# A change to a kernel

A Trainium2 kernel in Tile. Each change is traced through the code before it is run; then its result is given, and at the end why.

## The inputs

From the reference program:

~~~python
kernel_name = 'mk_gnn_resnorm_d2_gnn_r16_2f83c0'
~~~

The reference program's inputs, by name, type and shape:

~~~text
x: float32 [2500, 128]
src: int32 [82500]
dst: int32 [82500]
edge_attr_100: float32 [82500, 100]
edge_weight: float32 [82500]
L0_gnn_mlp_w1: float32 [6, 100, 128]
L0_gnn_mlp_b1: float32 [6, 128]
L0_gnn_mlp_w2: float32 [6, 128, 128]
L0_gnn_mlp_b2: float32 [6, 128]
L0_gnn_conv_w1: float32 [6, 128, 128]
L0_gnn_conv_w2: float32 [6, 128, 128]
L0_gnn_conv_b2: float32 [6, 128]
L0_gnn_lin_w: float32 [6, 128, 128]
L0_gnn_lin_b: float32 [6, 128]
L1_gnn_W1: float32 [3, 128, 128]
L1_gnn_b1: float32 [3, 128]
L1_gnn_W2: float32 [3, 128, 128]
L1_gnn_b2: float32 [3, 128]
L1_gnn_eps: float32 [3]
~~~

## The kernel

This version passes the check below. Parts that the changes do not touch are left out, as marked.

~~~python
import math
from contextlib import ExitStack
import numpy as np
import concourse.bass as bass
import concourse.tile as tile
from concourse import mybir
F32 = mybir.dt.float32
F16 = mybir.dt.float16
F8 = mybir.dt.float8e4
I32 = mybir.dt.int32
AF = mybir.ActivationFunctionType
OP = mybir.AluOpType
AX = mybir.AxisListType
PSUM = bass.MemoryType.PSUM
DRAM = bass.MemoryType.DRAM
N, E, D, G = 2500, 82500, 128, 100
L0, L1 = 6, 3
W = 125
NB = N // W
NE = 645
NTL = 68
NSP = 14
NW = NB + NSP
NG = 5
CAP = 128
R = 104
NS = NB * NW * 128
MAGIC = 1.5 * 2 ** 23
SLACK = 640
CUTOFF = 10.0
EAS, W1S, W2S, XS, H1S = 2.0 ** 13, 2.0 ** 8, 64.0, 4.0, 16.0
EA_MAX, PRE_MAX = 8.0, 44.0
def groups_of_pair(d):
    def buckets(w, q):
        return [(w, 4 * q + j) for j in range(4)]
    def spills(w, m):
        return [(w, NB + m + j) for j in range(4)]
    e = d + 1
    mix = [(d, NB + 12), (d, NB + 13), (e, NB), (e, NB + 1)]
    return [buckets(d, 0), spills(d, 0), buckets(d, 1), buckets(d, 2), spills(d, 4), buckets(d, 3), spills(d, 8),
            buckets(d, 4), mix, buckets(e, 0), spills(e, 2), buckets(e, 1), buckets(e, 2), spills(e, 6),
            buckets(e, 3), spills(e, 10), buckets(e, 4)]
GROUPS = [g for d in range(0, NB, 2) for g in groups_of_pair(d)]
NP = len(GROUPS)
CHUNKS = [list(range(c, min(NP, c + 3))) for c in range(0, NP, 3)]
NC = len(CHUNKS)
LATER = [p for c in [0, 1, 3, 4, 2] + list(range(5, NC)) for p in CHUNKS[c]]
TILES = [x for g in GROUPS for x in g]
AT = {x: o for o, x in enumerate(TILES)}
def is_spill(p):
    return GROUPS[p][0][1] >= NB
SPILLS = [p for p in range(NP) if is_spill(p)]
TURNED = {p for i, p in enumerate(SPILLS) if i % 2 == 0}
def t_groups(c):
    return [p for p in CHUNKS[c] if not is_spill(p)]
def st_len(c):
    return 512 * len(t_groups(c)) + 4 * W * len(CHUNKS[c])
# ... lines 58 to 73 left out
LO, HI = spill_ranges()
BLOCKS = {(d, m): [s for s in range(NB) if LO[d, s] <= m < HI[d, s]] for d in range(NB) for m in range(NSP)}
SPW = max(len(b) for b in BLOCKS.values()) * W + 3
def source_end(d, k):
    return W * (BLOCKS[d, k - NB][-1] + 1)
REST = 128
SEQ = [(p, b) for p in range(9) for b in range(5)] + [(REST, b) for b in range(5)]
SEQ += [(p, b) for p in range(9, 128) for b in range(5)]
def edges_of(x):
    p, b = x
    if p == REST:
        return 127
    return min(128, E - p * NE - 128 * b)
def bound(d):
    x = (d + 1) * (E // NB) + SLACK
    return max([50] + [i + 1 for i, (p, b) in enumerate(SEQ) if p < REST and p * NE + 128 * b < x])
def tables():
    t = np.stack([LO, HI]).reshape(1, 2, NB * NB) * 128.0
    return np.broadcast_to(t, (128, 2, NB * NB)).astype(np.float32).reshape(128, 2 * NB * NB)
def spread():
    e = np.arange(128 * NE)
    return (e + (NW * 128 - E // NB) * np.minimum(e // (E // NB), NB - 1)).astype(np.float32).reshape(128, NE)
def tile_bases():
    t = [W * k if k < NB else W * BLOCKS[d, k - NB][0] for d, k in TILES]
    return np.broadcast_to(np.array(t, np.float32), (128, len(t))).copy()
def adjacency_steps():
    ready = []
    for d in range(NB):
        for q in range(NG):
            need = [AT[d, 4 * q + 3]]
            need += [AT[d, NB + m] for m in range(NSP) if any(s // 4 == q for s in BLOCKS[d, m])]
            ready.append((max(need) // 4, d, q))
    steps, last = {}, -1
    for p, d, q in sorted(ready):
        last = max(p, last + 1)
        steps[last] = (d, q)
    return steps
ADJ = adjacency_steps()
LAG = 2
AHEAD, RATE, BACK = 12, 5, 1
PR = 6
def ring_sizes():
    used = {dq: p + LAG for p, dq in ADJ.items()}
    spl = [x for x in TILES if x[1] >= NB]
    sp = tr = 0
    for i, (d, k) in enumerate(spl):
        last = max([used[d, s // 4] for s in BLOCKS[d, k - NB]] + [AT[d, k] // 4 + 5])
        sp = max(sp, sum(1 for x in spl[i:] if AT[x] // 4 <= last))
    bg = [p for p in range(NP) if not is_spill(p)]
    for i, p in enumerate(bg):
        d, k = GROUPS[p][0]
        tr = max(tr, sum(1 for x in bg[i:] if x <= used[d, k // 4]))
    return sp, tr
SPT = 4 * max(sum(q in TURNED for q in range(p, p + PR)) for p in range(NP))
RING_SP, RING_TR = ring_sizes()
class Net:
    def __init__(self, ctx, tc, a, out):
        self.ctx, self.tc, self.nc, self.a, self.out = ctx, tc, tc.nc, a, out
        self.layers = L0
        self.dram = ctx.enter_context(tc.tile_pool(name="dram", bufs=1, space=DRAM))
        self.consts = ctx.enter_context(tc.tile_pool(name="consts", bufs=1))
    def ap(self, t, offset, dims):
        return bass.AP(tensor=t.tensor, offset=t.offset + offset, ap=[list(d) for d in dims])
    def const_tiles(self):
        nc, c = self.nc, self.consts
        ij = c.tile([128, 128], F32, name="ij")
        nc.gpsimd.iota(ij, pattern=[[1, 128]], base=0, channel_multiplier=-1,
                       allow_small_or_imprecise_dtypes=True)
        self.identf = c.tile([128, 128], F32, name="identf")
        nc.vector.tensor_scalar(self.identf, ij, 0.0, None, op0=OP.is_equal)
        self.ident = c.tile([128, 128], F16, name="ident")
        nc.vector.tensor_scalar(self.ident, ij, 0.0, None, op0=OP.is_equal)
        self.upper = c.tile([128, 128], F32, name="upper")
        nc.vector.tensor_scalar(self.upper, ij, 0.0, None, op0=OP.is_gt)
        self.onesf = c.tile([128, 128], F32, name="onesf")
        nc.vector.memset(self.onesf, 1.0)
        self.cols = c.tile([128, NB], F32, name="cols")
        nc.gpsimd.iota(self.cols, pattern=[[1, NB]], base=0, channel_multiplier=0,
                       allow_small_or_imprecise_dtypes=True)
        self.cols16 = c.tile([128, SPW], F16, name="cols16")
        nc.gpsimd.iota(self.cols16, pattern=[[1, SPW]], base=1, channel_multiplier=0,
                       allow_small_or_imprecise_dtypes=True)
        self.flags = c.tile([128, 32], F32, name="flags")
        nc.vector.memset(self.flags, 0.0)
        self.n_flags = 0
    def flag(self):
        self.n_flags += 1
        return self.flags[:, self.n_flags - 1:self.n_flags]
    def clear_rows(self):
        n = NSP * R
        for d in range(NB):
            self.nc.sync.dma_start(self.ap(self.rows, (d * NW + NB) * 128 * R, [[n, 128], [1, n]]), self.zero)
    def load_flat(self, eng, t, x):
        eng.dma_start(t[:112], self.ap(x, 0, [[NE, 112], [1, NE]]))
        eng.dma_start(t[112:127], self.ap(x, 112 * NE, [[NE, 15], [1, NE]]))
        eng.dma_start(t[127:128, :E - 127 * NE], self.ap(x, 127 * NE, [[NE, 1], [1, E - 127 * NE]]))
    def load_rows(self, pool, x, dt, name):
        nc = self.nc
        t = pool.tile([128, 6, 128], dt, name=name)
        nc.vector.memset(t[:, 5, :], 0)
        nc.sync.dma_start(t[:, :5, :], self.ap(x, 0, [[128, 128], [128 * 128, 5], [1, 128]]))
        nc.sync.dma_start(t[:4, 5, :], self.ap(x, 640 * 128, [[128, 4], [1, 128]]))
        nc.sync.dma_start(t[4:5, 5, :NTL], self.ap(x, 644 * 128, [[128, 1], [1, NTL]]))
        return t
    def cosine(self, ang, ln, hpi):
        nc, V = self.nc, self.nc.vector
        V.tensor_scalar(ang, ln, 0.0, CUTOFF, op0=OP.max, op1=OP.min)
        nc.scalar.activation(ang, ang, AF.Sin, bias=hpi, scale=-math.pi / CUTOFF)
        V.tensor_scalar(ang, ang, 1.0, 0.5, op0=OP.add, op1=OP.mult)
        V.scalar_tensor_tensor(ang, ln, CUTOFF, ang, op0=OP.is_le, op1=OP.mult)
        V.scalar_tensor_tensor(ang, ln, 0.0, ang, op0=OP.is_ge, op1=OP.mult)
    def prep(self):
        nc, tc, a, ctx = self.nc, self.tc, self.a, self.ctx
        V = nc.vector
        self.first = ExitStack()
        mp = self.first.enter_context(tc.tile_pool(name="slots", bufs=1, side="right"))
        self.posq = mp.tile([128, NE], I32, name="posq")
        self.meta = mp.tile([128, NE, 3], F32, name="meta")
        self.er = [mp.tile([128, 5, R], F32, name=f"er{i}") for i in range(4)]
        self.rows = self.dram.tile([NS, R], F32, name="rows")
        self.scattered, self.scatters = 0, []
        self.early = ExitStack()
        pre = self.early.enter_context(tc.tile_pool(name="pre", bufs=1))
        self.zero = pre.tile([128, NSP * R], F32, name="zero")
        n1 = E - 127 * NE
        src_i = pre.tile([128, NE], I32, name="src_i")
        dst_i = pre.tile([128, NE], I32, name="dst_i")
        ln = pre.tile([128, NE], F32, name="ln")
        V.memset(dst_i[96:, n1:], N - 1)
        V.memset(src_i[96:, n1:], NB * W + W // 2)
        V.memset(ln[96:, n1:], 0.0)
        self.load_flat(nc.sync, dst_i, a["dst"])
        self.load_flat(nc.scalar, src_i, a["src"])
        self.load_flat(nc.sync, ln, a["edge_weight"])
        tabs = pre.tile([128, 2, NB * NB], F32, name="tabs")
        nc.sync.dma_start(tabs.rearrange("p a d -> p (a d)"), a["tables"])
        even = pre.tile([128, NE], F32, name="even")
        nc.sync.dma_start(even, a["spread"])
        self.const_tiles()
        nc.gpsimd.memset(self.zero, 0.0)
        self.load_weights(pre)
        for k in range(4):
            V.memset(self.er[k][:, :, G:G + 1], 1.0)
        self.clear_rows()
        with tc.tile_pool(name="prep", bufs=1, space=PSUM) as pp:
            self._slots(pre, pp, src_i, dst_i, ln, tabs, even)
        for k in range(2):
            self.load_edges(k)
        for _ in range(20):
            self.scatter_chunk()
    def _slots(self, pre, pp, src_i, dst_i, ln, tabs, even):
        nc, V, P = self.nc, self.nc.vector, self.nc.gpsimd
        nn = NB * NB
        def flat(name, dt=F32):
            return pre.tile([128, NE], dt, name=name)
        def wide(name):
            t = pp.tile([128, 2, 512], F32, name=name)
            return t, t.rearrange("p a b -> p (a b)")[:, :NE]
        parts = ((0, 512), (512, NE))
        ang, cut = flat("ang"), flat("cut")
        hpi = pre.tile([128, 1], F32, name="hpi")
# ... lines 235 to 244 left out
        V.tensor_scalar(db, tmp, MAGIC, MAGIC, op0=OP.add, op1=OP.subtract)
# ... lines 246 to 248 left out
        V.tensor_scalar(sb, tmp2, MAGIC, MAGIC, op0=OP.add, op1=OP.subtract)
        V.scalar_tensor_tensor(key, rel, 32.0, sb, op0=OP.mult, op1=OP.add)
        ind = pre.tile([128, NB, NE], F16, name="ind")
        tall = pre.tile([128, NB], F32, name="tall")
        tot = pre.tile([128, NB], F32, name="tot")
        for s in range(NB):
            V.tensor_scalar(ind[:, s, :], sb, float(s), None, op0=OP.is_equal)
            junk = pre.tile([128, NE], F16, name="junka", bufs=2)
            nc.scalar.activation(junk, ind[:, s, :], AF.Copy, accum_out=tall[:, s:s + 1])
            junk = pre.tile([128, NE], F16, name="junkv", bufs=2)
# ... lines 259 to 264 left out
        here = pre.tile([128, 3, NB], F32, name="here")
# ... lines 266 to 272 left out
        def dview(r):
            return here[:, r, :, None].to_broadcast([128, NB, NB])
        def cells(name):
            t = pre.tile([128, NB, NB], F32, name=name)
            return t, t.rearrange("p d s -> p (d s)")
        hp, hflat = cells("hp")
        h2, _ = cells("h2")
        V.tensor_tensor(h2, dview(0), tot[:, None, :].to_broadcast([128, NB, NB]), op=OP.mult)
        V.tensor_tensor(tot, tall, tot, op=OP.subtract)
        V.tensor_tensor(hp, dview(1), tot[:, None, :].to_broadcast([128, NB, NB]), op=OP.mult)
        V.tensor_tensor(hp, hp, h2, op=OP.add)
        cnt = pp.tile([128, 512], F32, name="cnt")
        pfx = pp.tile([128, 512], F32, name="pfx")
# ... lines 286 to 288 left out
        init = pre.tile([128, NB], F32, name="init")
        V.tensor_tensor(h2, pview, dview(0), op=OP.mult)
        V.tensor_reduce(init, h2.rearrange("p d s -> p s d"), axis=AX.X, op=OP.add)
        V.tensor_scalar(init, init, 2047.0, None, op0=OP.min)
        f_span, f_dist, f_over, f_range, f_cross, f_few = (self.flag() for _ in range(6))
        f_order = self.flag()
        junk = pre.tile([128, NE], F16, name="junka", bufs=2)
# ... lines 296 to 307 left out
        gap = pre.tile([128, NB, 1], F32, name="gap")
        half = NB // 2
        lut = pre.tile([128, 2, NB], F32, name="lut")
        diag = pre.tile([128, 2, NB, 128], F16, name="diag")
        _, prank = wide("prank")
        _, pspill = wide("pspill")
        _, pdiff = wide("pdiff")
        full = float(NSP * 128)
        def spills():
# ... lines 317 to 319 left out
            yield lambda: V.tensor_reduce(f_over, gap.rearrange("p d o -> p (d o)"), axis=AX.X, op=OP.min)
            yield lambda: V.tensor_tensor(top[:, :, half:], top[:, :, half:], gap.to_broadcast([128, NB, half]), op=OP.add)
            yield lambda: V.tensor_tensor(offf, topf, overf, op=OP.subtract)
            for r in range(2):
# ... lines 324 to 333 left out
        def marks():
            for s in range(NB):
                for r in range(2):
                    nc.scalar.activation(diag[:, r, s, :], self.ident, AF.Copy, scale=lut[:, r, s:s + 1])
        for f in spills():
            f()
        bad = pre.tile([128, 2], F32, name="bad")
        pos = flat("pos")
        place = [(r, s) for s in range(NB) for r in range(2)]
        for s in range(NB):
            scan = pre.tile([128, NE], F16, name="scan", bufs=4)
            own = pre.tile([128, NE], F16, name="own", bufs=4)
# ... lines 346 to 351 left out
            if s == 12:
# ... lines 353 to 356 left out
                pb = pp.tile([128, 512], F32, name="cnt")
# ... lines 358 to 381 left out
        V.tensor_tensor(pos, pos, tmp, op=OP.add)
        self.to_columns(pp, pos, self.posq, V.tensor_copy)
    def to_columns(self, pp, t, out, copy):
        nc = self.nc
        p = pp.tile([128, 2, 512], F32, name="pspill")
        for b in range(5):
            nc.tensor.transpose(p[:, b // 4, (b % 4) * 128:(b % 4 + 1) * 128], t[:, b * 128:(b + 1) * 128], self.identf)
        o = out[:, :640].rearrange("i (p b) -> i b p", b=5)
        copy(o[:, :4, :], p[:, 0, :].rearrange("i (b p) -> i b p", b=4))
        copy(o[:, 4, :], p[:, 1, :128])
        copy(out[:, 640:NE], t[:, 640:NE])
    def load_weights(self, p):
        nc, c, a = self.nc, self.consts, self.a
        self.w1 = c.tile([G + 1, 2, L0, D], F16, name="w1")
        self.w2 = c.tile([128, 2, L0, D], F16, name="w2")
        self.b2 = c.tile([128, L0, D], F16, name="b2")
        self.cl = [c.tile([128, 3, D], F32, name=f"cl{i}") for i in range(2)]
        self.cb = c.tile([128, 2, L0], F32, name="cb")
        self.hT = c.tile([128, N], F32, name="hT")
        self.w1f = p.tile([G + 1, L0, D], F32, name="w1f")
        self.w2f = p.tile([128, L0, D], F32, name="w2f")
        self.b2f = p.tile([2, L0, D], F32, name="b2f")
        self.bc = p.tile([L0, 2, D], F32, name="bc")
        self.xr = [p.tile([W, 4, D], F32, name=f"xr{b}") for b in range(NG)]
# ... lines 406 to 415 left out
    def load_nodes(self, l):
        for k, n in enumerate(("c1", "c2", "lw")):
            self.nc.sync.dma_start(self.cl[l % 2][:, k], self.a[n][l])
    def weights(self):
        nc, c, V = self.nc, self.consts, self.nc.vector
        w1f, w2f, b2f, bc = self.w1f, self.w2f, self.b2f, self.bc
        self.ones16 = c.tile([128, 128], F16, name="ones16")
        V.memset(self.ones16, 1.0)
        self.zero = c.tile([16, 4 * W], F16, name="zero")
        V.memset(self.zero, 0.0)
        with self.tc.tile_pool(name="wl", bufs=1) as p, self.tc.tile_pool(name="wp", bufs=1, space=PSUM) as pp:
            for b in range(NG):
                t = pp.tile([128, 512], F32, name="px", bufs=2)
# ... lines 429 to 431 left out
            tb = pp.tile([128, 2, L0], F32, name="tb")
# ... lines 433 to 435 left out
            aw = p.tile([G + 1, L0, D], F32, name="aw")
            nc.scalar.activation(aw, w1f, AF.Abs)
            co = p.tile([128, 128], F32, name="co")
# ... lines 439 to 441 left out
            sw = pp.tile([128, 2, 512], F32, name="sw")
# ... lines 443 to 452 left out
            hi = p.tile([2, L0, D], F16, name="b2h")
            V.tensor_scalar(hi, b2f, W2S, None, op0=OP.mult)
            V.scalar_tensor_tensor(b2f, b2f, W2S, hi, op0=OP.mult, op1=OP.subtract)
            h1 = p.tile([2, L0, D], F32, name="b2d")
            V.tensor_tensor(h1, hi, b2f, op=OP.subtract)
            V.scalar_tensor_tensor(self.b2[:2], h1, self.identf[:2, 0:1], b2f, op0=OP.mult, op1=OP.add)
    def bank(self, kind, shape=None, dt=F32):
        tags = self.banks[kind]
        n = self.turn.get(tags, 0)
        self.turn[tags] = n + 1
        return self.ps.tile(shape or [128, 512], dt, name=f"ps_{tags[n % len(tags)]}", tag=tags[n % len(tags)])
    def open_main(self):
        nc, tc, c, ctx, V = self.nc, self.tc, self.consts, self.ctx, self.nc.vector
        self.C = c.tile([128, 4 * NP], F32, name="C")
        self.idx = c.tile([128, NB * NSP], I32, name="idx")
        self.xtab = [self.dram.tile([N, D], F32, name=f"xtab{i}") for i in range(2)]
        self.eaD = self.dram.tile([NP, 104, 1024], F16, name="eaD")
        self.STD = self.dram.tile([NC, 128, max(st_len(c) for c in range(NC))], F8, name="STD")
        self.AD = self.dram.tile([NB, 128, NB * W], F16, name="AD")
        nc.scalar.preload_act_table_set("natural_log_exp_and_others")
        self.half = c.tile([128, 1], F32, name="half")
        V.memset(self.half, 0.5)
        self.edge = ExitStack()
        self.st = self.edge.enter_context(tc.tile_pool(name="stream", bufs=2))
        self.wk = self.edge.enter_context(tc.tile_pool(name="work", bufs=2))
        self.p0 = self.first.enter_context(tc.tile_pool(name="first", bufs=2, side="right"))
        self.bases = self.p0.tile([128, 4 * NP], F32, name="bases", bufs=1)
        nc.scalar.dma_start(self.bases, self.a["bases"])
        self.ps = self.edge.enter_context(tc.tile_pool(name="ps", bufs=1, space=PSUM))
        self.turn = {}
        self.banks = {"pre": ("b0",), "w": ("b2",), "g": ("b4",), "nd": ("b5",), "agg": ("b6",), "rows": ("b1",), "tp": ("b7", "b3")}
        self.groups = [(l, p) for l in range(self.layers) for p in (LATER if l else range(NP))]
        self.info = {}
        self.xs = {}
        self.xready = set()
        self.later = {}
    def make_x(self, l, b):
        nc, V = self.nc, self.nc.vector
        p = self.bank("nd")
        for j in range(4):
# ... lines 493 to 495 left out
        x32 = self.wk.tile([W, 4, D], F32, name="x32", bufs=1)
        x32f = x32.rearrange("p j f -> p (j f)")
        nc.scalar.activation(x32f, p[:W], AF.Copy, scale=XS)
        xh = self.wk.tile([W, 4 * D], F16, name=f"xh{b}")
        xl = self.wk.tile([W, 4 * D], F16, name=f"xl{b}")
        V.tensor_copy(xh, x32f)
        V.tensor_tensor(xl, x32f, xh, op=OP.subtract)
# ... lines 503 to 510 left out
        p, _ = SEQ[5 * k]
# ... lines 512 to 521 left out
    def scatter_chunk(self):
# ... lines 523 to 530 left out
        i = nc.gpsimd.indirect_dma_start(
            out=self.rows, out_offset=bass.IndirectOffsetOnAxis(ap=self.posq[:n, o + b:o + b + 1], axis=0),
            in_=er[:n, b, :], in_offset=None)
        tc.declare_no_dep(i.ins, group="rows", reason="slots are unique, and a window is read once its edges are in")
        tc.add_to_no_dep_group("rows", i.ins)
        self.scatters.append(i.ins)
    def prep_load(self, c):
# ... lines 538 to 540 left out
        rw = self.p0.tile([128, 12, R], F32, name="rw", bufs=2)
        for j, p in enumerate(CHUNKS[c]):
            g = GROUPS[p]
            for i, n in ((0, 4),) if g[0][0] == g[3][0] else ((0, 2), (2, 2)):
# ... lines 545 to 550 left out
                for x in self.scatters[bound(g[i][0]) - BACK:bound(g[i][0])]:
                    self.tc.add_manual_dep(ld.ins, x.name, mybir.DependencyInfo(mybir.DependencyClass.Sync, mybir.DependencyReason.DATA), reason="edges of the window")
        self.rw[c] = rw
    def prep_cols(self, c):
        nc, V = self.nc, self.nc.vector
        rw = self.rw[c]
        n = 4 * len(CHUNKS[c])
        o = 4 * CHUNKS[c][0]
        lo = self.p0.tile([128, 2, 12], F32, name="loc", bufs=3)
        dl = self.dloc[c] = self.p0.tile([128, 12], F16, name="dloc", bufs=3)
# ... lines 561 to 563 left out
        while a < n:
            d = TILES[o + a][0]
            b = a
            while b < n and TILES[o + b][0] == d:
                b += 1
            V.tensor_scalar(dl[:, a:b], rw[:, a:b, G + 2], EAS, float(-W * d), op0=OP.mult, op1=OP.add)
            a = b
        for j, p in enumerate(CHUNKS[c]):
            if is_spill(p):
                m = self.spill_at[p]
                V.tensor_scalar(lo[:, 1, :4], rw[:, 4 * j:4 * j + 4, G + 1], EAS, -1.0, op0=OP.mult, op1=OP.add)
                V.tensor_scalar(self.idx[:, m:m + 4], lo[:, 1, :4], 0.0, float(self.end_of(p) - 1), op0=OP.max, op1=OP.min)
        self.loc[c] = lo
        self.ew[c] = self.st.tile([104, 3, 2, 512], F16, name="ew", bufs=3)
        self.ST[c] = self.st.tile([128, self.stw], F8, name="ST", bufs=6)
    def views(self, l, p):
        c = p // 3
        ST = self.ST[l * NC + c]
        tg = t_groups(c)
        s0 = 512 * len(tg) + 4 * W * (p % 3)
        S = ST[:, s0:s0 + 4 * W].rearrange("p (k n) -> p k n", k=4)
        if is_spill(p):
            return None, S
        i = tg.index(p)
        return ST[:, 512 * i:512 * i + 512].rearrange("p (k n) -> p k n", k=4), S
    def prep_rows(self, p):
        nc = self.nc
        c, j = divmod(p, 3)
        if j == 0:
            self.prep_cols(c)
        t = self.bank("rows")
        for i in range(4):
            nc.tensor.transpose(t[:104, i * 128:(i + 1) * 128], self.rw[c][:, 4 * j + i, :], self.identf)
        self.pt[p] = t
    def prep_high(self, p):
        c, j = divmod(p, 3)
        self.nc.scalar.activation(self.ew[c][:, j, 0, :], self.pt[p][:104], AF.Copy, scale=EAS)
    def prep_low(self, p):
        c, j = divmod(p, 3)
        ew, t = self.ew[c], self.pt.pop(p)
        self.nc.vector.scalar_tensor_tensor(ew[:, j, 1, :], t[:104], EAS, ew[:, j, 0, :], op0=OP.mult, op1=OP.subtract)
        n = len(CHUNKS[c])
        if j == n - 1:
            self.nc.sync.dma_start(self.ap(self.eaD, 3 * c * 104 * 1024, [[1024, 104], [104 * 1024, n], [1, 1024]]),
                                   ew[:, :n].rearrange("p a b c -> p a (b c)"))
    def prep_marks(self, p):
        V = self.nc.vector
        c, j = divmod(p, 3)
        lo = self.loc[c]
        _, S = self.views(0, p)
        V.tensor_tensor(S, self.cols16[:, None, :W].to_broadcast([128, 4, W]),
                        self.dloc[c][:, 4 * j:4 * j + 4, None].to_broadcast([128, 4, W]), op=OP.is_equal, saturate=False)
        if not is_spill(p):
            self.tr[p] = self.p0.tile([128, 4, 128], F16, name="tr", bufs=RING_TR)
        for i, (d, k) in enumerate(GROUPS[p]):
            if k < NB:
                r, n = self.tr[p][:, i, :], 128
            else:
                self.sp[d, k] = self.p0.tile([128, SPW], F16, name="sp", bufs=RING_SP)
                n = W * len(BLOCKS[d, k - NB]) + 3
                r = self.sp[d, k][:, :n]
            V.tensor_scalar(r, self.cols16[:, :n], lo[:, 0, 4 * j + i:4 * j + i + 1], None, op0=OP.is_equal)
    def turn_buckets(self, p):
        nc = self.nc
        T, _ = self.views(0, p)
        t = self.bank("tp", [128, 4, 128], F16)
        for i in range(4):
            nc.tensor.transpose(t[:, i, :], self.tr[p][:, i, :], self.ident)
        return lambda: nc.scalar.activation(T, t, AF.Copy, saturate=False)
    def turn_spill(self, d, k):
        nc = self.nc
        n = len(BLOCKS[d, k - NB])
        t = self.bank("tp", [128, 8, 128], F16)
        for b in range(n):
            nc.tensor.transpose(t[:, b, :], self.sp[d, k][:, b * W:b * W + 128], self.ident)
        self.spT[d, k] = self.p0.tile([128, 7, 128], F8, name="spT", bufs=SPT)
        return lambda: nc.scalar.activation(self.spT[d, k][:, :n], t[:, :n], AF.Copy, saturate=False)
    def turns(self, p):
        if 0 <= p < NP and not is_spill(p):
            yield self.turn_buckets(p)
        for j in range(4):
            if p - j in TURNED:
                yield self.turn_spill(*GROUPS[p - j][j])
    def store_marks(self, p):
        c = p // 3
        if p == CHUNKS[c][-1]:
            self.nc.sync.dma_start(self.STD[c][:, :st_len(c)], self.ST[c][:, :st_len(c)])
    def prep_pairs(self, p):
        if p in ADJ:
            self.adjacency(*ADJ[p])
    def adjacency(self, d, q):
        nc = self.nc
        p = self.bank("tp")
        for b in range(4):
            s = 4 * q + b
            o = AT[d, s]
            mm = [(self.tr[o // 4][:, b, :], o)]
            for m in range(LO[d, s], HI[d, s]):
                x = (s - BLOCKS[d, m][0]) * W
                mm.append((self.sp[d, NB + m][:, x:x + 128], AT[d, NB + m]))
            for i, (t, o) in enumerate(mm):
                nc.tensor.matmul(p[:, b * W:(b + 1) * W], t, self.views(0, o // 4)[1][:, o % 4, :],
                                 start=(i == 0), stop=(i == len(mm) - 1))
        def store():
            st = self.p0.tile([128, 4 * W], F16, name="ast", bufs=2)
            nc.scalar.activation(st, p[:, :4 * W], AF.Copy)
            nc.sync.dma_start(self.ap(self.AD, d * 128 * NB * W + q * 4 * W, [[NB * W, 128], [1, 4 * W]]), st)
        self.held.append(store)
    def load_chunk(self, l, c):
        nc = self.nc
        n = len(CHUNKS[c])
        ew = self.st.tile([104, 3, 2, 512], F16, name="ew", bufs=3)
        nc.sync.dma_start(ew[:, :n].rearrange("p a b c -> p a (b c)"),
                          self.ap(self.eaD, 3 * c * 104 * 1024, [[1024, 104], [104 * 1024, n], [1, 1024]]))
        ST = self.st.tile([128, self.stw], F8, name="ST", bufs=6)
        nc.sync.dma_start(ST[:, :st_len(c)], self.STD[c][:, :st_len(c)])
        self.ew[l * NC + c], self.ST[l * NC + c] = ew, ST
    def end_of(self, p):
        return max(source_end(d, k) for d, k in GROUPS[p])
    def sG(self, t):
        l, p = self.groups[t]
        if not is_spill(p) or (l == 0 and p in TURNED):
            return
        nc = self.nc
        G4 = self.wk.tile([128, 4, D], F32, name="G", bufs=4)
        for i in range(4):
            m = self.spill_at[p] + i
            nc.gpsimd.indirect_dma_start(
                out=G4[:, i, :], out_offset=None, in_=self.xtab[l % 2][:self.end_of(p), :],
                in_offset=bass.IndirectOffsetOnAxis(ap=self.idx[:, m:m + 1], axis=0))
        self.info[t]["G"] = G4
    def sA(self, t):
        nc = self.nc
        l, g = self.groups[t]
        ew = self.ew[l * NC + g // 3]
        p = self.bank("pre")
        for i, (a, b) in enumerate(((0, 0), (0, 1), (1, 0))):
            nc.tensor.matmul(p, self.w1[:, a, l, :], ew[:G + 1, g % 3, b, :], start=(i == 0), stop=(i == 2))
        self.info[t]["pre"] = p
    def sB(self, t):
        nc = self.nc
        f = self.info[t]
        e = self.wk.tile([128, 512], F32, name="e")
        nc.scalar.activation(e, f["pre"], AF.Exp, scale=1.0 / (EAS * W1S))
        f["e"] = e
    def sB2a(self, t):
        f = self.info[t]
        f["h"] = self.wk.tile([128, 512], F32, name="h", bufs=4)
        self.nc.scalar.activation(f["h"], f["e"], AF.Ln, bias=0.5, scale=0.5)
    def sB2b(self, t):
        f = self.info[t]
        f["hh"] = self.wk.tile([128, 512], F16, name="hh", bufs=6)
        self.nc.scalar.activation(f["hh"], f["e"], AF.Ln, bias=0.5, scale=0.5)
    def sC(self, t):
        f = self.info[t]
        f["hl"] = self.wk.tile([128, 512], F16, name="hl", bufs=4)
        eng = self.nc.gpsimd if self.pool_low(t) else self.nc.vector
        eng.tensor_tensor(f["hl"], f["h"], f["hh"], op=OP.subtract)
    def pool_low(self, t):
        return self.groups[t][0] > 0 and t % 3 == 0
    def sD(self, t):
        nc = self.nc
        l, g = self.groups[t]
        f = self.info[t]
        w = self.bank("w")
        nc.tensor.matmul(w, self.ones16, self.b2[:, l, None, :].to_broadcast([128, 4, D]), start=True, stop=False)
        for j in range(4):
            o = w[:, j * D:(j + 1) * D]
            hh, hl = f["hh"][:, j * 128:(j + 1) * 128], f["hl"][:, j * 128:(j + 1) * 128]
            nc.tensor.matmul(o, hh, self.w2[:, 0, l, :], start=False, stop=False)
            nc.tensor.matmul(o, hh, self.w2[:, 1, l, :], start=False, stop=False)
            nc.tensor.matmul(o, hl, self.w2[:, 0, l, :], start=False, stop=(j == 3))
        f["w"] = w
    def sD2(self, t):
        nc = self.nc
        l, g = self.groups[t]
        f = self.info[t]
        if not is_spill(g):
            q = GROUPS[g][0][1] // 4
            p = self.bank("g")
            xh, xl = self.xs[l, q]
            T, _ = self.views(l, g)
            for j in range(4):
                o = p[:, j * D:(j + 1) * D]
                nc.tensor.matmul(o, T[:W, j, :], xh[:, j * D:(j + 1) * D], start=True, stop=False)
                nc.tensor.matmul(o, T[:W, j, :], xl[:, j * D:(j + 1) * D], start=False, stop=True)
            f["G"] = p.rearrange("p (j f) -> p j f", j=4)
        elif l == 0 and g in TURNED:
            p = self.bank("g")
            for j, (d, k) in enumerate(GROUPS[g]):
                o = p[:, j * D:(j + 1) * D]
                T = self.spT.pop((d, k))
                mm = [(b, s, x) for b, s in enumerate(BLOCKS[d, k - NB]) for x in range(2)]
                for i, (b, s, x) in enumerate(mm):
                    nc.tensor.matmul(o, T[:W, b, :], self.xs[0, s // 4][x][:, s % 4 * D:(s % 4 + 1) * D],
                                     start=(i == 0), stop=(i == len(mm) - 1))
            f["G"] = p.rearrange("p (j f) -> p j f", j=4)
    def sE(self, t):
        V = self.nc.vector
        _, g = self.groups[t]
        f = self.info[t]
        gc = self.wk.tile([128, 4, D], F32, name="gc")
        V.tensor_tensor(gc, f["G"], self.C[:, 4 * g:4 * g + 4, None].to_broadcast([128, 4, D]), op=OP.mult)
        f["gc"] = gc
    def sE2(self, t):
        V = self.nc.vector
        f = self.info[t]
        f["msg"] = self.wk.tile([128, 512], F32, name="msg", bufs=4)
        V.tensor_tensor(f["msg"], f["w"], f["gc"].rearrange("p j f -> p (j f)"), op=OP.mult)
    def sM(self, t):
        f = self.info[t]
        f["mh"] = self.wk.tile([128, 512], F16, name="mh", bufs=4)
        self.nc.scalar.activation(f["mh"], f["msg"], AF.Copy)
    def sL(self, t):
        f = self.info[t]
        f["ml"] = self.wk.tile([128, 512], F16, name="ml", bufs=3)
        self.nc.vector.tensor_tensor(f["ml"], f["msg"], f["mh"], op=OP.subtract)
    def sF(self, t):
        nc = self.nc
        l, g = self.groups[t]
        f = self.info[t]
        _, S = self.views(l, g)
        for j, (d, k) in enumerate(GROUPS[g]):
            first, last = self.ends[min(l, 1), d]
            if d % 4 == 0 and (g, j) == first:
                self.agg = self.bank("agg")
                if l > 0 and d == 0:
                    nc.tensor.matmul(self.agg[:, :4 * W], self.zero[:, :128], self.zero, start=True, stop=False)
            o = self.agg[:, d % 4 * W:(d % 4 + 1) * W]
            whole = l > 0 and d < 4
            for m in ("mh", "ml"):
                nc.tensor.matmul(o, f[m][:, j * 128:(j + 1) * 128], S[:, j, :],
                                 start=((g, j) == first and m == "mh" and not whole),
                                 stop=((g, j) == last and m == "ml" and not (whole and d % 4 < 3)))
        del self.info[t]
        if d % 4 == 3 and (g, 3) == self.ends[min(l, 1), d][1]:
            self.node_stage(t, l, d // 4, self.agg)
    def node_stage(self, t, l, b, agg):
        nc, V, wk = self.nc, self.nc.vector, self.wk
        n = 4 * W
        f = {}
        h = self.hT[:, b * n:(b + 1) * n]
        def n1():
            f["ag"] = wk.tile([128, n], F32, name="ag", bufs=1)
            V.tensor_scalar(f["ag"], agg[:, :n], 1.0 / (W2S * XS), None, op0=OP.mult)
            f["x2"] = self.bank("nd")
            nc.tensor.matmul(f["x2"][:, :n], self.cl[l % 2][:, 1], f["ag"], start=True, stop=True)
        def n2():
            x2, cb = f["x2"][:, :n], self.cb[:, 0, l:l + 1]
            e = wk.tile([128, n], F32, name="na", bufs=1)
            r = wk.tile([128, n], F32, name="nr", bufs=1)
            nc.scalar.activation(e, x2, AF.Abs, bias=cb)
            V.tensor_scalar(r, x2, cb, 0.0, op0=OP.add, op1=OP.max)
            nc.scalar.activation(e, e, AF.Exp, scale=-1.0)
            nc.scalar.activation(e, e, AF.Ln, bias=self.half, scale=0.5)
            V.tensor_tensor(r, r, e, op=OP.add)
            f["s"] = r
        def n3():
            f["lin"] = self.bank("nd")
            nc.tensor.matmul(f["lin"][:, :n], self.cl[l % 2][:, 2], f["s"], start=True, stop=True)
        def n4():
            V.scalar_tensor_tensor(h, f["lin"][:, :n], self.cb[:, 1, l:l + 1], h, op0=OP.add, op1=OP.add)
        def n5():
            if l + 1 < self.layers:
                self.make_x(l + 1, b)
            else:
                self.norm_first(b)
        for i, s in zip((0, 1, 2, 3, 3), (n1, n2, n3, n4, n5)):
            self.later.setdefault(t + 4 + i, []).append(s)
    def upto(self, f, t):
        while self.at.get(f, 0) <= min(t, len(self.groups) - 1):
            f(self.at.get(f, 0))
            self.at[f] = self.at.get(f, 0) + 1
    def first_step(self, t):
        def prep(f, u, *x):
            return f(u, *x) if 0 <= u < NP else None
        up = self.upto
        turns = self.turns(t + PR - 2)
        def turn():
            return next(turns, lambda: None)
        for c in self.held:
            c()
        self.held = []
        c0, c1 = turn(), turn()
        assert next(turns, None) is None
        up(self.sM, t - 2)
        up(self.sL, t - 3)
        up(self.sF, t - 4)
        prep(self.prep_high, t + PR - 1)
        up(self.sE, t - 1)
        up(self.sE2, t - 1)
        up(self.sC, t + 2)
        up(self.sB, t + 3)
        up(self.sB2a, t + 3)
        c0()
        up(self.sB2b, t + 3)
        c1()
        up(self.sD2, t)
        up(self.sA, t + 4)
        up(self.sD, t)
        prep(self.prep_low, t + PR - 1)
        prep(self.prep_rows, t + PR)
        prep(self.prep_marks, t + PR)
        prep(self.store_marks, t + PR - 2)
        self.prep_pairs(t + PR - LAG)
    def later_step(self, t):
        for off, f in ((5, self.sA), (4, self.sB), (-2, self.sM), (4, self.sB2a), (4, self.sB2b), (-1, self.sE), (-3, self.sL),
                       (-1, self.sE2), (0, self.sD), (0, self.sD2), (-4, self.sF), (2, self.sC)):
            self.upto(f, t + off)
    def edge_layers(self):
        n = len(self.groups)
        self.dloc, self.held = {}, []
        self.ST, self.ew, self.rw, self.loc, self.tr, self.sp, self.pt, self.spT = {}, {}, {}, {}, {}, {}, {}, {}
        self.stw = max(st_len(c) for c in range(NC))
        self.spill_at = {p: 4 * i for i, p in enumerate(p for p in range(NP) if is_spill(p))}
        self.ends = {}
        for l, order in ((0, range(NP)), (1, LATER)):
            for p in order:
                for j, (d, _) in enumerate(GROUPS[p]):
                    self.ends[l, d] = (self.ends.get((l, d), ((p, j),))[0], (p, j))
        gq = 0
        self.at = {}
        LD, GA = 3, 5
        self.info = {t: {} for t in range(n)}
        for t in range(-LD - PR - 3, n + 12):
            pl = t + PR + LD
            if 0 <= pl < NP and pl % 3 == 0:
                self.prep_load(pl // 3)
            if pl < NP:
                want = min(len(SEQ), bound(max(x[0] for x in GROUPS[min(NP - 1, max(0, pl + 5))])) + AHEAD)
                for _ in range(RATE):
                    if self.scattered < want:
                        self.scatter_chunk()
            l, p = divmod(t, NP)
            if t >= 0 and p == 16 and l + 1 < self.layers:
                self.load_nodes(l + 1)
            u = t + 7
            if NP <= u < n and self.groups[u][1] % 3 == 0:
                self.load_chunk(self.groups[u][0], self.groups[u][1] // 3)
            while gq < n and gq <= t + GA:
                l, p = self.groups[gq]
                if is_spill(p):
                    if not all((l, b) in self.xready for b in range((self.end_of(p) - 1) // (4 * W) + 1)):
                        break
                    if l == 0 and gq >= t + PR:
                        break
                self.sG(gq)
                gq += 1
            if t == NP:
                assert not self.held
                self.first.close()
                self.late = self.ctx.enter_context(self.tc.tile_pool(name="late", bufs=1, side="right"))
                self.open_late()
            if t == n - 20:
                self.load_pairs(0, 0, self.late)
            if t == NP:
                self.banks.update(g=("b4", "b7"), pre=("b0", "b1"), w=("b2", "b3"))
            if t < NP:
                self.first_step(t)
            else:
                self.later_step(t)
            for s in self.later.pop(t, []):
                s()
        assert not self.later and self.scattered == len(SEQ)
    def open_late(self):
        nc, a, p, V = self.nc, self.a, self.late, self.nc.vector
        self.v1 = p.tile([128, L1, D], F32, name="v1", bufs=1)
        self.v2 = p.tile([128, L1, D], F32, name="v2", bufs=1)
        self.vb1 = p.tile([128, L1], F32, name="vb1", bufs=1)
        self.vb2 = p.tile([128, L1, D], F32, name="vb2", bufs=1)
        self.eye = p.tile([128, L1, 2, D], F16, name="eye", bufs=1)
        self.x1 = p.tile([W, NB, D], F32, name="x1", bufs=1)
        self.hs = {}
        self.AT = {}
        nc.sync.dma_start(self.v1, a["v1"].rearrange("l g f -> g l f"))
        nc.sync.dma_start(self.v2, a["v2"].rearrange("l g f -> g l f"))
        nc.sync.dma_start(self.vb2.rearrange("p l f -> p (l f)"), self.ap(a["vb2"], 0, [[0, 128], [1, L1 * D]]))
        br = p.tile([L1, D], F32, name="br", bufs=1)
        nc.sync.dma_start(br, a["vb1"])
        tb = self.bank("nd")
        nc.tensor.transpose(tb[:, :L1], br, self.identf[:L1, :L1])
        V.tensor_copy(self.vb1, tb[:, :L1])
        ep = p.tile([128, L1], F32, name="ep", bufs=1)
        nc.sync.dma_start(ep, self.ap(a["eps"], 0, [[0, 128], [1, L1]]))
        V.tensor_scalar(ep, ep, 1.0, None, op0=OP.add)
        for l in range(L1):
            V.tensor_scalar(self.eye[:, l, 0], self.identf, ep[:, l:l + 1], None, op0=OP.mult)
            V.scalar_tensor_tensor(self.eye[:, l, 1], self.identf, ep[:, l:l + 1], self.eye[:, l, 0],
                                   op0=OP.mult, op1=OP.subtract)
    def norm(self, y, out, pool):
        nc, V = self.nc, self.nc.vector
        m = pool.tile([W, 4, 4], F32, name="lnm", bufs=2)
        q = pool.tile([W, 4, D], F32, name="lnq", bufs=1)
        V.tensor_reduce(m[:, 0], y, axis=AX.X, op=OP.add)
        V.tensor_scalar(m[:, 0], m[:, 0], 1.0 / D, None, op0=OP.mult)
        V.tensor_tensor(y, y, m[:, 0, :, None].to_broadcast([W, 4, D]), op=OP.subtract)
        V.tensor_tensor(q, y, y, op=OP.mult)
        V.tensor_reduce(m[:, 1], q, axis=AX.X, op=OP.add)
        V.tensor_scalar(m[:, 1], m[:, 1], 1.0 / D, 1e-5, op0=OP.mult, op1=OP.add)
        nc.scalar.activation(m[:, 2], m[:, 1], AF.Ln)
        nc.scalar.activation(m[:, 2], m[:, 2], AF.Exp, scale=-0.5)
        V.tensor_tensor(m[:, 3], m[:, 2], m[:, 2], op=OP.mult)
        V.tensor_tensor(m[:, 3], m[:, 3], m[:, 1], op=OP.mult)
        V.tensor_scalar(m[:, 3], m[:, 3], -0.5, 1.5, op0=OP.mult, op1=OP.add)
        V.tensor_tensor(m[:, 2], m[:, 2], m[:, 3], op=OP.mult)
        V.tensor_tensor(out, y, m[:, 2, :, None].to_broadcast([W, 4, D]), op=OP.mult)
        return m[:, 1]
    def check_below(self, v, lim, tmp):
        V = self.nc.vector
        n = v.shape[0]
        f = self.flag()[:n]
        V.tensor_scalar(tmp, v, lim, None, op0=OP.is_lt)
        V.tensor_reduce(f, tmp, axis=AX.X, op=OP.min)
        V.tensor_scalar(f, f, -1.0, 1.0, op0=OP.mult, op1=OP.add)
    def load_rows_of(self, x, b, t):
        nc = self.nc
        for lo, hi in ((0, 112), (112, W)):
            nc.sync.dma_start(t[lo:hi], self.ap(x, (4 * b * W + lo) * D, [[D, hi - lo], [W * D, 4], [1, D]]))
    def norm_first(self, b):
        nc, V, p = self.nc, self.nc.vector, self.late
        xr = p.tile([W, 4, D], F32, name="xr", bufs=2)
        self.load_rows_of(self.a["x"], b, xr)
# ... lines 986 to 992 left out
        tmp = p.tile([W, 4], F32, name="chk")
        self.check_below(v, 1e30, tmp)
        self.split_rows(0, b, o, p)
    def split_rows(self, l, b, h, p):
        nc, V = self.nc, self.nc.vector
        hh = p.tile([W, 4, D], F16, name=f"lh{b}")
        hl = p.tile([W, 4, D], F16, name=f"ll{b}")
        nc.scalar.activation(hh, h, AF.Copy, scale=H1S)
        V.scalar_tensor_tensor(hl.rearrange("p j f -> p (j f)"), h.rearrange("p j f -> p (j f)"), H1S,
                               hh.rearrange("p j f -> p (j f)"), op0=OP.mult, op1=OP.subtract)
        self.hs[l, b] = (hh, hl)
    def load_pairs(self, l, b, pool):
        nc = self.nc
        t = pool.tile([128, 4, NB * W], F16, name="AT")
        for w in range(4):
            nc.sync.dma_start(t[:, w, :], self.AD[4 * b + w])
        self.AT[l, b] = t
    def dense_layers(self):
        nc, V = self.nc, self.nc.vector
        self.edge.close()
        p = self.ctx.enter_context(self.tc.tile_pool(name="dense", bufs=2))
        self.ps = self.ctx.enter_context(self.tc.tile_pool(name="ps1", bufs=1, space=PSUM))
# ... lines 1015 to 1017 left out
        def gather(l, b):
            A = self.AT[l, b]
            g = self.bank("agg")
            for s in range(NB):
                hh, hl = self.hs[l, s // 4]
                for i, x in enumerate((hh, hl)):
                    nc.tensor.matmul(g[:, :n], x[:, s % 4, :], A[:W, :, s * W:(s + 1) * W], start=(s == 0 and i == 0),
                                     stop=(s == NB - 1 and i == 1))
                if s == NB - 5:
                    own = self.hs[l, b]
# ... lines 1028 to 1032 left out
        def mlp(l, b, g):
            z = p.tile([128, n], F32, name="z")
# ... lines 1035 to 1037 left out
            r = p.tile([128, n], F32, name="r")
# ... lines 1039 to 1042 left out
            h = p.tile([W, 4, D], F32, name="h")
            V.tensor_tensor(h, row[:W].rearrange("p (j f) -> p j f", j=4),
                            self.vb2[:W, l, None, :].to_broadcast([W, 4, D]), op=OP.add)
            if l + 1 < L1:
                sq = p.tile([W, 4 * D], F32, name="sq", bufs=1)
                sm = p.tile([W, 1], F32, name="sm")
                tmp = p.tile([W, 1], F32, name="chk1")
# ... lines 1050 to 1053 left out
            else:
                V.tensor_tensor(h, h, self.x1[:, 4 * b:4 * b + 4, :], op=OP.add)
                v = self.norm(h, h, p)
                tmp = p.tile([W, 4], F32, name="chk")
# ... lines 1058 to 1061 left out
        for i, (l, b) in enumerate(order):
            if b == 0 and pend:
                mlp(*pend.pop())
            g = gather(l, b)
# ... lines 1066 to 1073 left out
    def verdict(self):
        nc, V = self.nc, self.nc.vector
        with self.tc.tile_pool(name="vd", bufs=1) as p, self.tc.tile_pool(name="vdp", bufs=1, space=PSUM) as pp:
            m = p.tile([128, 1], F32, name="m")
            V.tensor_reduce(m, self.flags, axis=AX.X, op=OP.max)
            t = pp.tile([1, 128], F32, name="t")
            nc.tensor.transpose(t, m, self.identf)
            r = p.tile([1, 1], F32, name="r")
            V.tensor_reduce(r, t, axis=AX.X, op=OP.max)
            i = p.tile([1, 1], I32, name="i")
            V.tensor_scalar(i, r, 0.0, None, op0=OP.is_gt)
            return nc.values_load(i, min_val=0, max_val=1)
    def general(self):
        nc, tc, a, V = self.nc, self.tc, self.a, self.nc.vector
        with ExitStack() as ctx:
            c = ctx.enter_context(tc.tile_pool(name="gc", bufs=1))
            p = ctx.enter_context(tc.tile_pool(name="gw", bufs=2))
            ps = ctx.enter_context(tc.tile_pool(name="gp", bufs=1, space=PSUM))
            n = 4 * W
            cdr = self.dram.tile([1, 128 * NE], F32, name="cdr")
            tab = self.dram.tile([N, D], F32, name="gtab")
            iota = c.tile([128, NG, n], F32, name="giota")
            nc.gpsimd.iota(iota.rearrange("p q k -> p (q k)"), pattern=[[1, N]], base=0, channel_multiplier=0,
                           allow_small_or_imprecise_dtypes=True)
            half = c.tile([128, 1], F32, name="ghalf")
            V.memset(half, 0.5)
            hpi = c.tile([128, 1], F32, name="ghpi")
            V.memset(hpi, math.pi / 2)
            hT = c.tile([128, N], F32, name="gh")
            agg = c.tile([128, N], F32, name="gagg")
            x1 = c.tile([W, NB, D], F32, name="gx1")
            w = [c.tile([128, D], F32, name=f"gw{i}") for i in range(5)]
            bb = c.tile([128, D], F32, name="gbb")
            cols = c.tile([128, 3], F32, name="gcols")
            ln = self.load_rows(c, a["edge_weight"], F32, "gln")
            ang = c.tile([128, 6, 128], F32, name="gang")
# ... lines 1110 to 1112 left out
            def bank(name):
                return ps.tile([128, 512], F32, name=name)
            def to_features(rows, b):
                t = bank("gt")
                for j in range(4):
                    nc.tensor.transpose(t[:, j * W:(j + 1) * W], rows[:, j, :], self.identf[:W, :W])
                V.tensor_copy(hT[:, b * n:(b + 1) * n], t[:, :n])
            def rows_of(x, b, name):
                t = p.tile([W, 4, D], F32, name=name)
                self.load_rows_of(x, b, t)
                return t
            def store_rows(dst, b, t):
                nc.sync.dma_start(self.ap(dst, 4 * b * W * D, [[D, W], [W * D, 4], [1, D]]), t)
            def softplus(x, out, bias, k):
                e = p.tile([128, 512], F32, name="ge")
                if bias is None:
                    nc.scalar.activation(e[:, :k], x, AF.Abs)
                    V.tensor_scalar(out, x, 0.0, None, op0=OP.max)
                else:
                    nc.scalar.activation(e[:, :k], x, AF.Abs, bias=bias)
                    V.tensor_scalar(out, x, bias, 0.0, op0=OP.add, op1=OP.max)
                nc.scalar.activation(e[:, :k], e[:, :k], AF.Exp, scale=-1.0)
                nc.scalar.activation(e[:, :k], e[:, :k], AF.Ln, bias=half, scale=0.5)
                V.tensor_tensor(out, out, e[:, :k], op=OP.add)
            def column(x, off, m, dt, name):
                t = p.tile([128, 1], dt, name=name)
                with nc.allow_non_contiguous_dma(reason="one number to a partition"):
                    nc.sync.dma_start(t[:m], x[bass.ds(off, m)].rearrange("(e o) -> e o", o=1))
                return t
            def sweep(message):
                V.memset(agg, 0.0)
                def tile_of(off, m):
                    si = column(a["src"], off, m, I32, "gsi")
                    di = column(a["dst"], off, m, I32, "gdi")
                    df = p.tile([128, 1], F32, name="gdf")
                    V.tensor_copy(df[:m], di[:m])
                    x = p.tile([128, D], F32, name="gx")
                    nc.gpsimd.indirect_dma_start(out=x[:m], out_offset=None, in_=tab,
                                                 in_offset=bass.IndirectOffsetOnAxis(ap=si[:m, :1], axis=0))
                    msg = message(off, m, x)
                    for q in range(NG):
                        oh = p.tile([128, n], F32, name="goh")
                        V.tensor_scalar(oh[:m], iota[:m, q, :], df[:m], None, op0=OP.is_equal)
                        t = ps.tile([128, 512], F32, name="gs", bufs=2)
                        nc.tensor.matmul(t[:, :n], msg[:m], oh[:m], start=True, stop=True)
                        V.tensor_tensor(agg[:, q * n:(q + 1) * n], agg[:, q * n:(q + 1) * n], t[:, :n], op=OP.add)
                with tc.For_i(0, (NE - 1) * 128, 128) as off:
# ... lines 1160 to 1163 left out
            for l in range(L0):
# ... lines 1165 to 1171 left out
                for b in range(NG):
# ... lines 1173 to 1176 left out
                    r = p.tile([W, 4, D], F32, name="gr")
                    V.tensor_copy(r.rearrange("p j f -> p (j f)"), t[:W])
                    store_rows(tab, b, r)
                def message(off, m, x):
                    e = p.tile([128, G + 1], F32, name="gea")
# ... lines 1182 to 1186 left out
                    et = p.tile([128, 128], F32, name="get")
# ... lines 1188 to 1190 left out
                    h = p.tile([128, 128], F32, name="ghh")
# ... lines 1192 to 1194 left out
                    ww = p.tile([128, D], F32, name="gww")
# ... lines 1196 to 1199 left out
                for b in range(NG):
# ... lines 1201 to 1203 left out
                    h = p.tile([128, n], F32, name="gn")
# ... lines 1205 to 1219 left out
            for l in range(L1):
# ... lines 1221 to 1229 left out
                for b in range(NG):
                    t = bank("gt")
                    nc.tensor.matmul(t[:, :n], w[0], agg[:, b * n:(b + 1) * n], start=True, stop=True)
                    h = p.tile([128, n], F32, name="gn")
# ... lines 1234 to 1237 left out
                    r = p.tile([W, 4, D], F32, name="gr")
                    V.tensor_tensor(r, t[:W].rearrange("p (j f) -> p j f", j=4), bb[:W, None, :].to_broadcast([W, 4, D]),
                                    op=OP.add)
                    if l + 1 < L1:
# ... lines 1242 to 1247 left out
def run_net(tc, a, out, force=False, layers=L0):
    engines = {getattr(mybir.EngineType, e) for e in ("PE", "Activation", "DVE", "SP")}
    with ExitStack() as top:
# ... lines 1251 to 1264 left out
        if force:
            tc.nc.vector.memset(net.flag(), 1.0)
        v = net.verdict()
        with tc.If(v > 0):
            net.general()
INPUTS = {"x": "x", "src": "src", "dst": "dst", "ea": "edge_attr_100", "edge_weight": "edge_weight",
# ... lines 1271 to 1274 left out
def kernel(**inputs):
# ... lines 1276 to 1283 left out
    a = {k[3:]: nc.dram_tensor(k, v.shape, mybir.dt.from_np(v.dtype), kind="ExternalInput").ap() for k, v in arrays.items()}
    out = nc.dram_tensor("out", (N, D), F32, kind="ExternalOutput").ap()
# ... lines 1286 to 1289 left out
~~~

## The check

Each version is built for the chip and then run in the instruction-level simulator with its race detector on. The run must end, and the outputs must be finite and agree with the reference within bounds. A version can fail by a data race, a semaphore race, a deadlock, NaN or inf, wrong values, a read of memory that it has not written, or a refusal by the build. The simulator fills memory that was never written with NaN and refuses most reads of bytes that still belong to an earlier tile. Tile gives a tile its slot at its first write; tiles of one tag take their slots in the order in which the code first writes them, while other ready work may be reordered; a deadlock over slots is found when the kernel is built.

## Change 1, to the kernel above

~~~diff
--- before.py
+++ after.py
@@ -682,7 +682,7 @@
         return max(source_end(d, k) for d, k in GROUPS[p])
     def sG(self, t):
         l, p = self.groups[t]
-        if not is_spill(p) or (l == 0 and p in TURNED):
+        if not self.by_rows(t):
             return
         nc = self.nc
         G4 = self.wk.tile([128, 4, D], F32, name="G", bufs=4)
@@ -758,7 +758,12 @@
                     nc.tensor.matmul(o, T[:W, b, :], self.xs[0, s // 4][x][:, s % 4 * D:(s % 4 + 1) * D],
                                      start=(i == 0), stop=(i == len(mm) - 1))
             f["G"] = p.rearrange("p (j f) -> p j f", j=4)
+    def by_rows(self, t):
+        l, g = self.groups[t]
+        return is_spill(g) and not (l == 0 and g in TURNED)
     def sE(self, t):
+        if self.by_rows(t):
+            return
         V = self.nc.vector
         _, g = self.groups[t]
         f = self.info[t]
@@ -767,9 +772,16 @@
         f["gc"] = gc
     def sE2(self, t):
         V = self.nc.vector
+        _, g = self.groups[t]
         f = self.info[t]
-        f["msg"] = self.wk.tile([128, 512], F32, name="msg", bufs=4)
-        V.tensor_tensor(f["msg"], f["w"], f["gc"].rearrange("p j f -> p (j f)"), op=OP.mult)
+        msg = f["msg"] = self.wk.tile([128, 512], F32, name="msg", bufs=4)
+        if not self.by_rows(t):
+            V.tensor_tensor(msg, f["w"], f["gc"].rearrange("p j f -> p (j f)"), op=OP.mult)
+            return
+        for j in range(4):
+            o = slice(j * D, (j + 1) * D)
+            V.scalar_tensor_tensor(msg[:, o], f["G"][:, j, :], self.C[:, 4 * g + j:4 * g + j + 1], f["w"][:, o],
+                                   op0=OP.mult, op1=OP.mult)
     def sM(self, t):
         f = self.info[t]
         f["mh"] = self.wk.tile([128, 512], F16, name="mh", bufs=4)
~~~

### Trace

1. The diff, hunk by hunk.
 - `sG`: the skip test becomes `if not self.by_rows(t)`. It governs the four gathers into tag "G" (work pool, bufs=4).
 - New method `by_rows(t)`: reads `self.groups[t]`, `is_spill`, `TURNED`.
 - `sE`: returns at once for by-rows groups, so no "gc" tile (bufs=2) is written for them.
 - `sE2`: other groups keep the old multiply. By-rows groups get four `scalar_tensor_tensor` instructions over [128,128] slices, reading `f["G"]` (SBUF), one column of `self.C` (SBUF) and a quarter of `f["w"]` (PSUM b2, later b2/b3), writing quarters of "msg" (bufs=4).
 - No semaphore, shape, pool or bank table is edited.

2. The test in `sG`. Old: skip if `not is_spill(p) or (l == 0 and p in TURNED)`. New: skip if `not (is_spill(g) and not (l == 0 and g in TURNED))`. By De Morgan these are the same set. With l=0, the spill positions of the first pair are 1, 4, 6, 8, 10, 13, 15. `TURNED` takes even indices of `SPILLS`: 1, 6, 10, 15. So by-rows groups are 4, 8, 13 in that pair at layer 0, and all seven at layers 1 to 5. The gathers issued are unchanged.

3. Does each group still have a "G" of the right kind when read? For t=0 (bucket): `sD2` sets `f["G"]` to a PSUM view, `sE` makes gc, `sE2` uses gc. For t=1 (spill, TURNED, l=0): `by_rows` is False, the `elif l == 0 and g in TURNED` branch sets G, gc follows. For t=4: `sD2` takes neither branch, `sG` stored `self.info[t]["G"] = G4`, `sE` returns, and `sE2` reads G4. For l=3, g=6: the second branch of `sD2` needs l == 0, so G4 again. No path reads `f["gc"]` without `sE` having written it, because both stages call the same predicate on the same t. `upto` advances `self.at[f]` after the early return as well.

4. Operand order of the new instruction. `V.scalar_tensor_tensor(msg[:, o], f["G"][:, j, :], C column, f["w"][:, o], op0=OP.mult, op1=OP.mult)` matches the form at `self.b2[:2], h1, self.identf[:2, 0:1], b2f`: out, in0, scalar, in1. It gives (G·C)·w. The old pair gave gc = G·C in F32, then w·gc. Both are two fp32 products with the same grouping, so the values agree within at most rounding detail.

5. Indices. For g=4, j=0..3 the columns are C[:,16] to C[:,19], the same four that `self.C[:, 4 * g:4 * g + 4, None]` broadcast over D. For the last group, g = NP-1 = 212 (12 full pairs of 17 plus d=24 would reach pair d=24, e=25): does `GROUPS` even contain e=25? NB = 2500/125 = 20, so d runs 0 to 18, ten pairs, and NP = 170. The last column is 4·169+3 = 679, inside `[128, 4 * NP]` = 680; this corrects the 212. Slices of msg and w are 0:128, 128:256, 256:384, 384:512, covering all 512 columns once, so `sM` and `sL` read nothing unwritten.

6. Legality on VectorE. G4, C and msg are F32 in SBUF; w is F32 in PSUM. One tensor input comes from PSUM and the pointer scalar does not count, so the Trainium skill's limit of one PSUM tensor input holds. All operands start at partition 0 with 128 partitions, hence one quadrant: there is no pair of SBUF tensor inputs starting in different quadrants. The scalar is [128,1]. Output is F32, so no low-precision question arises.

7. Who writes C before the read? `sE` read the same columns in the same step, immediately before `sE2`. The C write lies in unprinted lines; both stages run at t-1 in `first_step` and in `later_step`, so the read moves only a few instructions later in program order, never ahead of the writer.

8. PSUM: can the first quarter read of w begin while PE still writes columns 128:512 of the same bank? `sD(t-1)` was issued in step t-1 in full, 13 matmuls, before `sE2(t-1)` in step t. Slice j=0 overlaps only some of them by address. Tile, however, serializes any same-bank pair of two engines inside a tensor, so the DVE read waits for all 13. In the other direction, `sD(t)` takes b2 again only on release of the tile, which depends on all accessors, the four new reads included. No collision remains.

9. Lifetime of "G", the risky one. Its release now waits for `sE2` and therefore for w. At step t, `sG(t+5)` is emitted before `sE2(t-1)`, so groups t-1 to t+5 can be live: seven consecutive groups. Layer 0, by-rows only: 4, 8, 13 in the first pair, at most two in a window. Later layers use `LATER`, whose start is groups 0 to 5, 9 to 14, 6, 7, 8, 15, 16, 17: spills sit at positions 1, 4, 7, 10, 12, 14, 15, 18, 21, 23. Window 9 to 15 has 10, 12, 14, 15: four. Window 12 to 18 has 12, 14, 15, 18: four. In a natural pair, 4 to 10 has 4, 6, 8, 10: four. bufs=4 holds them; a reused slot belongs to group t-2 or older, whose `sE2` is already emitted.

10. Could the Pool queue lock? The gather for t+5 may wait for `sE2` of a group ≤ t-2, which needs `sD` of it, which needs its `sC`, perhaps on gpsimd by `pool_low`. `sC` runs at offset +2, so that subtraction was emitted at least four steps earlier, ahead of the gather. `sD` for it needs b2 or b3 freed by still older `sE2`. Every edge points to older work, so no cycle forms.

11. "gc" and "msg" rings. gc is written and read within one step, only by fewer groups now. msg takes its slot at the j=0 write; `sM` reads it a step later and `sL` two steps later (`sL` at t-3 precedes `sE2` at t-1), so three tiles are live against four slots, as the code had. The quarter writes are disjoint, and `sM` depends on all four through tile tracking.

12. Boundary t=NP=170: `sE2(169)` runs from `later_step` after `self.first.close()`. Group 169 is a bucket group (`buckets(e, 4)`), and in any case C is in consts while G, msg and gc are in "work"; none lives in the closed pool. `self.banks.update` alters later bank choices only; `f["w"]` keeps its own tile.

13. Same-engine neighbours: the four new instructions read nothing that another of them writes. The removed gc write took with it only its own dependence on the gathers and C, which the new instructions carry directly. SBUF use does not grow.

14. Weighing: the riskiest new access is the late read of G4 in `sE2`, which holds a gather slot until w is complete; `bufs=4` against at most four live spills, with `sE2(t-2)` already emitted, closes it. The partial PSUM reads are closed by bank-level ordering. No fault was found, so the forecast is that the version passes.

Verdict before the run: it passes the check (chance of passing: 93 in 100).

### Result

The version passed the check.

## Why change 1 passed

A near version was refused by the build:

~~~text
AssertionError: scalar_tensor_tensor: in0 and in1 cannot both be in PSUM; an instruction reads at most one non-scalar input from PSUM (copy one to SBUF first)
  line 918, in edge_layers: self.first_step(t)
  line 850, in first_step: up(self.sE, t - 1)
  line 832, in upto: f(self.at.get(f, 0))
  line 768, in sE: V.scalar_tensor_tensor(msg[:, o], f["w"][:, o], self.C[:, 4 * g + j:4 * g + j + 1], f["G"][:, j, :],
~~~

From that version to this one:

~~~diff
--- before.py
+++ after.py
@@ -683,5 +683,5 @@
     def sG(self, t):
         l, p = self.groups[t]
-        if not is_spill(p) or (l == 0 and p in TURNED):
+        if not self.by_rows(t):
             return
         nc = self.nc
@@ -759,12 +759,27 @@
                                      start=(i == 0), stop=(i == len(mm) - 1))
             f["G"] = p.rearrange("p (j f) -> p j f", j=4)
+    def by_rows(self, t):
+        l, g = self.groups[t]
+        return is_spill(g) and not (l == 0 and g in TURNED)
     def sE(self, t):
+        if self.by_rows(t):
+            return
+        V = self.nc.vector
+        _, g = self.groups[t]
+        f = self.info[t]
+        gc = self.wk.tile([128, 4, D], F32, name="gc")
+        V.tensor_tensor(gc, f["G"], self.C[:, 4 * g:4 * g + 4, None].to_broadcast([128, 4, D]), op=OP.mult)
+        f["gc"] = gc
+    def sE2(self, t):
         V = self.nc.vector
         _, g = self.groups[t]
         f = self.info[t]
         msg = f["msg"] = self.wk.tile([128, 512], F32, name="msg", bufs=4)
+        if not self.by_rows(t):
+            V.tensor_tensor(msg, f["w"], f["gc"].rearrange("p j f -> p (j f)"), op=OP.mult)
+            return
         for j in range(4):
             o = slice(j * D, (j + 1) * D)
-            V.scalar_tensor_tensor(msg[:, o], f["w"][:, o], self.C[:, 4 * g + j:4 * g + j + 1], f["G"][:, j, :],
+            V.scalar_tensor_tensor(msg[:, o], f["G"][:, j, :], self.C[:, 4 * g + j:4 * g + j + 1], f["w"][:, o],
                                    op0=OP.mult, op1=OP.mult)
     def sM(self, t):
@@ -849,4 +864,5 @@
         prep(self.prep_high, t + PR - 1)
         up(self.sE, t - 1)
+        up(self.sE2, t - 1)
         up(self.sC, t + 2)
         up(self.sB, t + 3)
@@ -865,5 +881,5 @@
     def later_step(self, t):
         for off, f in ((5, self.sA), (4, self.sB), (-2, self.sM), (4, self.sB2a), (4, self.sB2b), (-1, self.sE), (-3, self.sL),
-                       (0, self.sD), (0, self.sD2), (-4, self.sF), (2, self.sC)):
+                       (-1, self.sE2), (0, self.sD), (0, self.sD2), (-4, self.sF), (2, self.sC)):
             self.upto(f, t + off)
     def edge_layers(self):
~~~

The rule comes from the message and from a skill page: a VectorE instruction may take at most one tensor input from PSUM. `sD` always leaves `f["w"]` in PSUM. `f["G"]` varies. For bucket groups, and for layer-0 groups in `TURNED`, `sD2` sets it to `p.rearrange(...)` of a PSUM bank of kind "g"; for the other groups `sG` sets it to the SBUF tile `G4`.

The near version fused the two products for every group, and the build stopped in `sE` with "in0 and in1 cannot both be in PSUM". The message does not name the group; likely it is group 0, a bucket group, the first that `sE` reaches.

Here `if not self.by_rows(t):` in `sE2` sends the PSUM-G groups through the old pair. `sE` reads G from PSUM into SBUF "gc", and `sE2` then reads only w from PSUM. The fused form is left to `is_spill(g) and not (l == 0 and g in TURNED)`, exactly the set that `sG` gathers into SBUF; `sG` now calls the same predicate. The column of `self.C` is a pointer scalar in SBUF and does not count.

Holding G4 until `sE2` also fits: at most four by-rows groups fall in any window of seven, against `bufs=4`.

The trace in hindsight. The forecast was right. Step 3 (which memory G lies in for each kind of group) with step 6 (one PSUM tensor input in the fused form) decided it; neither says outright that the excluded groups would put two inputs in PSUM. Step 11 is false at "three tiles are live against four slots": `sL(t-3)` is emitted before `sE2(t-1)`, so two msg tiles, t-2 and t-1, are live. Step 9's count of four holds on recount, as do 170 groups, column 679 and 13 matmuls. Step 7 rested on the left-out lines that write C. Its "immediately before `sE2`" is true of `first_step` only: `later_step` runs `sL` between `sE` and `sE2`, which does not alter its conclusion. The pass settles the doubts about G's longer lifetime and the Pool queue for the simulator only; nothing was run on a chip.

To carry over. When two VectorE products are fused into one instruction with two tensor inputs, check for every branch that sets an operand whether it lies in PSUM or SBUF. Then check that the predicate choosing the fused form selects only the branches that leave at most one tensor input in PSUM.
